# Second attention block: new schedule for loading and splitting the next group's weights, with the low-part subtraction moved from GpSimd to VectorE

A Trainium2 kernel in raw Bass, reviewed for correctness before it was run.

## The reference

~~~python
import numpy as np
import jax
import jax.numpy as jnp
def _softmax(x, axis=-1):
    return jax.nn.softmax(x, axis=axis)
def _gelu(x):
    return jax.nn.gelu(x, approximate=True)
def _silu(x):
    return jax.nn.silu(x)
def _sigmoid(x):
    return jax.nn.sigmoid(x)
def _layernorm(x, axis=-1, eps=1e-05):
    m = jnp.mean(x, axis=axis, keepdims=True)
    v = jnp.var(x, axis=axis, keepdims=True)
    return (x - m) / jnp.sqrt(v + eps)
def _scatter_add(tgt, idx, src, axis=0):
    return tgt.at[idx].add(src)
def _segment_sum(src, seg, n):
    return jax.ops.segment_sum(src, seg, n)
kernel_name = 'mk_sandwich_d1_jaxref_r8_a1e629'
def setup_inputs(seed: int=0):
    np.random.seed(seed)
    _w = jnp.asarray
    def _L0_attn_setup():
        import jax, jax.numpy as jnp
        import numpy as np
        D_MODEL = 256
        N_HEADS = 16
        D_HEAD = D_MODEL // N_HEADS
        key = jax.random.key(seed)
        ks = jax.random.split(key, 5)
        s = 0.02
        return {'x': jax.random.normal(ks[0], (4, 256, D_MODEL), dtype=jnp.float32), 'Wq': jax.random.normal(ks[1], (D_MODEL, D_MODEL), dtype=jnp.float32) * s, 'Wk': jax.random.normal(ks[2], (D_MODEL, D_MODEL), dtype=jnp.float32) * s, 'Wv': jax.random.normal(ks[3], (D_MODEL, D_MODEL), dtype=jnp.float32) * s, 'Wo': jax.random.normal(ks[4], (D_MODEL, D_MODEL), dtype=jnp.float32) * s}
    _L0_attn_in = _L0_attn_setup()
    def _L0_ffn_setup():
        import jax, jax.numpy as jnp
        import numpy as np
        H = 256
        NH = 32
        KVH = 4
        HD = 128
        E = 32
        TOPK = 8
        I = 128
        EPS = 1e-05
        THETA = 10000.0
        def _rmsnorm(x, w, eps=EPS):
            xf = x.astype(jnp.float32)
            var = jnp.mean(xf * xf, axis=-1, keepdims=True)
            return (w * (xf * jax.lax.rsqrt(var + eps))).astype(x.dtype)
        def _rope(x, pos):
            d = x.shape[-1]
            inv_freq = 1.0 / THETA ** (jnp.arange(0, d, 2, dtype=jnp.float32) / d)
            ang = pos.astype(jnp.float32)[:, None] * inv_freq[None, :]
            cos = jnp.cos(ang)[None, :, None, :]
            sin = jnp.sin(ang)[None, :, None, :]
            x1, x2 = jnp.split(x, 2, axis=-1)
            return jnp.concatenate([x1 * cos - x2 * sin, x1 * sin + x2 * cos], axis=-1)
        key = jax.random.key(seed)
        ks = jax.random.split(key, 16)
        s = 0.02
        n = lambda k, shape: jax.random.normal(k, shape, dtype=jnp.float32) * s
        return {'hidden_states': jax.random.normal(ks[0], (1, 64, H), dtype=jnp.float32), 'ln1_w': jnp.ones((H,), jnp.float32), 'ln2_w': jnp.ones((H,), jnp.float32), 'Wq': n(ks[1], (H, NH * HD)), 'Wk': n(ks[2], (H, KVH * HD)), 'Wv': n(ks[3], (H, KVH * HD)), 'Wo': n(ks[4], (NH * HD, H)), 'Wr': n(ks[5], (H, E)), 'expert_bias': jax.random.normal(ks[6], (E,), dtype=jnp.float32) * 0.1, 'Wg': n(ks[7], (E, H, I)), 'Wu': n(ks[8], (E, H, I)), 'Wd': n(ks[9], (E, I, H)), 'Wsg': n(ks[10], (H, I)), 'Wsu': n(ks[11], (H, I)), 'Wsd': n(ks[12], (I, H))}
    _L0_ffn_in = _L0_ffn_setup()
    _d = {'L0_attn_x': _L0_attn_in['x'], 'L0_attn_Wq': _L0_attn_in['Wq'], 'L0_attn_Wk': _L0_attn_in['Wk'], 'L0_attn_Wv': _L0_attn_in['Wv'], 'L0_attn_Wo': _L0_attn_in['Wo'], 'L0_ffn_ln1_w': _L0_ffn_in['ln1_w'], 'L0_ffn_ln2_w': _L0_ffn_in['ln2_w'], 'L0_ffn_Wq': _L0_ffn_in['Wq'], 'L0_ffn_Wk': _L0_ffn_in['Wk'], 'L0_ffn_Wv': _L0_ffn_in['Wv'], 'L0_ffn_Wo': _L0_ffn_in['Wo'], 'L0_ffn_Wr': _L0_ffn_in['Wr'], 'L0_ffn_expert_bias': _L0_ffn_in['expert_bias'], 'L0_ffn_Wg': _L0_ffn_in['Wg'], 'L0_ffn_Wu': _L0_ffn_in['Wu'], 'L0_ffn_Wd': _L0_ffn_in['Wd'], 'L0_ffn_Wsg': _L0_ffn_in['Wsg'], 'L0_ffn_Wsu': _L0_ffn_in['Wsu'], 'L0_ffn_Wsd': _L0_ffn_in['Wsd']}
    _x0 = _d['L0_attn_x']
    _d['L0_attn_x'] = jax.random.normal(jax.random.fold_in(jax.random.key(seed), 1), (4, 256, 256), dtype=_x0.dtype)
    del _x0
    return _d
def reference(L0_attn_x, L0_attn_Wq, L0_attn_Wk, L0_attn_Wv, L0_attn_Wo, L0_ffn_ln1_w, L0_ffn_ln2_w, L0_ffn_Wq, L0_ffn_Wk, L0_ffn_Wv, L0_ffn_Wo, L0_ffn_Wr, L0_ffn_expert_bias, L0_ffn_Wg, L0_ffn_Wu, L0_ffn_Wd, L0_ffn_Wsg, L0_ffn_Wsu, L0_ffn_Wsd):
    def _L0_attn_ref(x, Wq, Wk, Wv, Wo):
        import jax, jax.numpy as jnp
        import numpy as np
        D_MODEL = 256
        N_HEADS = 16
        D_HEAD = D_MODEL // N_HEADS
        B, T, D = x.shape
        H, Dh = (N_HEADS, D_HEAD)
        q = (x @ Wq.T).reshape(B, T, H, Dh).transpose(0, 2, 1, 3)
        k = (x @ Wk.T).reshape(B, T, H, Dh).transpose(0, 2, 1, 3)
        v = (x @ Wv.T).reshape(B, T, H, Dh).transpose(0, 2, 1, 3)
        scale = Dh ** (-0.5)
        scores = jnp.einsum('bhqd,bhkd->bhqk', q, k) * scale
        causal = jnp.tril(jnp.ones((T, T), dtype=bool))
        scores = jnp.where(causal, scores, -jnp.inf)
        attn = jax.nn.softmax(scores, axis=-1)
        out = jnp.einsum('bhqk,bhkd->bhqd', attn, v)
        out = out.transpose(0, 2, 1, 3).reshape(B, T, D)
        return out @ Wo.T
    def _L0_ffn_ref(hidden_states, ln1_w, ln2_w, Wq, Wk, Wv, Wo, Wr, expert_bias, Wg, Wu, Wd, Wsg, Wsu, Wsd):
        import jax, jax.numpy as jnp
        import numpy as np
        H = 256
        NH = 32
        KVH = 4
        HD = 128
        E = 32
        TOPK = 8
        I = 128
        EPS = 1e-05
        THETA = 10000.0
        def _rmsnorm(x, w, eps=EPS):
            xf = x.astype(jnp.float32)
            var = jnp.mean(xf * xf, axis=-1, keepdims=True)
            return (w * (xf * jax.lax.rsqrt(var + eps))).astype(x.dtype)
        def _rope(x, pos):
            d = x.shape[-1]
            inv_freq = 1.0 / THETA ** (jnp.arange(0, d, 2, dtype=jnp.float32) / d)
            ang = pos.astype(jnp.float32)[:, None] * inv_freq[None, :]
            cos = jnp.cos(ang)[None, :, None, :]
            sin = jnp.sin(ang)[None, :, None, :]
            x1, x2 = jnp.split(x, 2, axis=-1)
            return jnp.concatenate([x1 * cos - x2 * sin, x1 * sin + x2 * cos], axis=-1)
        B, S, _ = hidden_states.shape
        resid = hidden_states
        h = _rmsnorm(hidden_states, ln1_w)
        pos = jnp.arange(S)
        q = (h @ Wq).reshape(B, S, NH, HD)
        k = (h @ Wk).reshape(B, S, KVH, HD)
        v = (h @ Wv).reshape(B, S, KVH, HD)
        q = _rope(q, pos)
        k = _rope(k, pos)
        rep = NH // KVH
        k = jnp.repeat(k, rep, axis=2)
        v = jnp.repeat(v, rep, axis=2)
        scores = jnp.einsum('bqhd,bkhd->bhqk', q, k) / jnp.sqrt(jnp.float32(HD))
        causal = jnp.tril(jnp.ones((S, S), dtype=bool))
        scores = jnp.where(causal[None, None], scores, jnp.float32(-1000000000.0))
        attn = jax.nn.softmax(scores, axis=-1)
        o = jnp.einsum('bhqk,bkhd->bqhd', attn, v).reshape(B, S, NH * HD) @ Wo
        x = resid + o
        resid = x
        h = _rmsnorm(x, ln2_w)
        t = h.reshape(-1, H)
        T = t.shape[0]
        router_scores = jax.nn.sigmoid(t @ Wr)
        _, idx = jax.lax.top_k(router_scores + expert_bias[None, :], TOPK)
        w = jnp.take_along_axis(router_scores, idx, axis=1)
        w = w / jnp.sum(w, axis=-1, keepdims=True)
        wfull = jnp.zeros((T, E), jnp.float32).at[jnp.arange(T)[:, None], idx].set(w)
        g = jnp.einsum('th,ehi->tei', t, Wg)
        u = jnp.einsum('th,ehi->tei', t, Wu)
        act = jax.nn.silu(g) * u
        moe = jnp.einsum('tei,te,eih->th', act, wfull, Wd)
        shared = jax.nn.silu(t @ Wsg) * (t @ Wsu) @ Wsd
        return resid + (moe + shared).reshape(B, S, H)
    x = L0_attn_x
    x = x + _layernorm(_L0_attn_ref(_layernorm(x, axis=-1), L0_attn_Wq, L0_attn_Wk, L0_attn_Wv, L0_attn_Wo), axis=-1)
    x = x + _layernorm(_L0_ffn_ref(_layernorm(x, axis=-1), L0_ffn_ln1_w, L0_ffn_ln2_w, L0_ffn_Wq, L0_ffn_Wk, L0_ffn_Wv, L0_ffn_Wo, L0_ffn_Wr, L0_ffn_expert_bias, L0_ffn_Wg, L0_ffn_Wu, L0_ffn_Wd, L0_ffn_Wsg, L0_ffn_Wsu, L0_ffn_Wsd), axis=-1)
    return x
_drawn_inputs = setup_inputs
def setup_inputs(seed=0):
    import zlib
    import numpy as np
    out = dict(_drawn_inputs(seed))
    spreads = {'L0_ffn_ln1_w': (1.0, 0.6), 'L0_ffn_ln2_w': (1.0, 0.6)}
    factors = {'L0_ffn_Wq': 8.0,
     'L0_ffn_Wk': 8.0,
     'L0_ffn_Wr': 8.0,
     'L0_ffn_expert_bias': 8.0,
     'L0_ffn_Wg': 8.0,
     'L0_ffn_Wu': 8.0,
     'L0_ffn_Wd': 8.0,
     'L0_ffn_Wsg': 8.0,
     'L0_ffn_Wsu': 8.0,
     'L0_ffn_Wsd': 8.0}
    for name, (base, spread) in spreads.items():
        noise = np.random.default_rng([zlib.crc32(name.encode()), seed]).standard_normal(out[name].shape)
        drawn = base * np.exp(spread * noise) if base else spread * noise
        out[name] = jnp.asarray(drawn.astype(out[name].dtype))
    for name, factor in factors.items():
        out[name] = (out[name] * factor).astype(out[name].dtype)
    return out
~~~

## The kernel before

This version passed the check below.

Parts that the change does not touch are left out, as marked.

~~~python
from contextlib import ExitStack
import numpy as np
import concourse.bass as bass
from concourse import mybir
F32 = mybir.dt.float32
F32R = mybir.dt.float32r
BF16 = mybir.dt.bfloat16
ALU = mybir.AluOpType
ACT = mybir.ActivationFunctionType
AX = mybir.AxisListType.X
PART = 128
NB, SEQ, D = 4, 256, 256
NC = D // PART
NTT = SEQ // PART
NT = NB * NTT
SLOT = 2 * NC * SEQ
EPS = 1e-5
NEG = -1e30
HPI, PAIRS = 8, 4
PCOLS = PART + SEQ
A_HEADS, A_DH = 16, 16
A_ITS = NB * A_HEADS // HPI
A_QKV = 3 * HPI * A_DH
STACK = 64
KV, DH = 4, 128
B_ITS = NB * KV
B_QKV = HPI * DH + 2 * DH
B_WQ = NC * B_QKV
B_WO = HPI * D
B_W = B_WQ + B_WO
WQUART = B_W // 4
NE, TOPK, FF = 32, 8, 128
EW = 2 * NC * FF + D
def wait(eng, sem, value):
    if isinstance(value, int) and value <= 0:
        return
    eng.wait_ge(sem, value)
def three(nc, out, w_hi, w_lo, m_hi, m_lo, start, stop, skip=False):
    nc.tensor.matmul(out, w_lo, m_hi, start=start, stop=False, skip_group_check=skip)
    nc.tensor.matmul(out, w_hi, m_lo, start=False, stop=False, skip_group_check=skip)
    return nc.tensor.matmul(out, w_hi, m_hi, start=False, stop=stop, skip_group_check=skip)
class Machine:
# ... lines 43 to 51 left out
    def sb(self, name, shape, dt=F32, ctx=None):
        return (ctx or self.ctx).enter_context(self.nc.sbuf_tensor(self.tag + name, shape, dt))
    def sem(self, name, ctx=None):
        return (ctx or self.ctx).enter_context(self.nc.semaphore(self.tag + name))
class Norm:
    LN = (0,)
    RMS = (2,)
    LN_AND_RMS = (0, 1)
    def __init__(self, m, ctx, name, kinds=LN):
        self.m, self.kinds = m, kinds
        K = len(kinds)
# ... lines 63 to 72 left out
    def link(self, instruction):
        self.steps += 1
        instruction.then_inc(self.step, 1)
        return self.steps
    def moments(self, dve, b, tile, arrived=None):
        nc = self.m.nc
        lo, hi = NTT * b, NTT * (b + 1)
# ... lines 80 to 123 left out
class Turn:
    def __init__(self, m, ctx, name, src, dst, banks=(0, 1, 2, 3), weight=None):
        self.m, self.src, self.dst, self.weight, self.banks = m, src, dst, weight, banks
        self.rows_ready = m.sem(name + "_rows_ready", ctx=ctx)
# ... lines 128 to 130 left out
    def bank(self, b):
        return self.m.banks[:, self.banks[b], :].rearrange("p (c t) -> p c t", c=NC)
    def slot(self, b, part, c):
        at = b * SLOT + part * NC * SEQ + c * SEQ
        return self.dst[:, at:at + SEQ]
# ... lines 136 to 152 left out
    def vector(self, dve, b):
# ... lines 154 to 160 left out
        last.then_inc(self.lo_done, 1)
def pipeline(stages, between=None):
    for s in range(NB + max(lag for lag, _ in stages)):
        for lag, stage in stages:
# ... lines 165 to 168 left out
def prepare(m, dram):
    nc = m.nc
    m.tag = "pre_"
    with ExitStack() as ctx:
# ... lines 173 to 209 left out
        def _(pool):
            for buf in (m.ident, m.ident16, m.mask, m.mask_neg):
                nc.gpsimd.memset(buf[:], 0.0).then_inc(zeroed, 1)
            pool.wait_ge(zeroed, 4)
            for buf in (m.ident, m.ident16):
# ... lines 215 to 251 left out
        w_scale = [float(A_DH) ** -0.5, 1.0, 1.0, 1.0]
        def act_weights(act, i):
            act.wait_ge(w_turned, i + 1)
            dst, src = w_views(i, 0)
            nc.scalar.activation(dst, src, ACT.Copy, scale=w_scale[i]).then_inc(w_hi, 1)
        def act_rows(act, b):
            for t in range(NTT * b, NTT * (b + 1)):
# ... lines 259 to 261 left out
        def _(act):
# ... lines 263 to 276 left out
            nc.scalar.activation(m.rope_t[:], w_bank(0), ACT.Copy, scale=-1.0)
        def dve_weights(dve, i):
            dve.wait_ge(w_hi, i + 1)
            dst, src = w_views(i, 1)
            hi, _ = w_views(i, 0)
# ... lines 282 to 299 left out
class Attention:
    DRAIN = 5
    ITS = UNITS = 0
    UNROLL = 1
    LATE_NEXT = False
    POOL_NORMALISES = False
# ... lines 306 to 341 left out
    COPIED = 3
# ... lines 343 to 354 left out
    def bank_free(self, it, n):
        return n - 2 if isinstance(it, int) and it == 0 else n
    def pe_scores(self, pe, it, p, P):
        nc, m = self.m.nc, self.m
# ... lines 359 to 382 left out
    def stage(self, it, p, lag):
        P = PAIRS * it + p - lag
        if isinstance(P, int) and not 0 <= P < PAIRS * self.ITS:
            return None
        return it + (p - lag) // PAIRS, (p - lag) % PAIRS, P
    def early_unit(self, p, units):
        return self.schedule[p][0] if units and self.schedule[p] else None
    def late_unit(self, it, p, units):
        if p == 0:
            known = isinstance(it, int) and not 0 < it < self.ITS
            return None if known or len(self.schedule[-1]) < 2 else (it, self.schedule[-1][1])
        return (it + 1, self.schedule[p - 1][1]) if units and len(self.schedule[p - 1]) > 1 else None
    def slot_pe(self, pe, it, p, units=True):
        if now := self.stage(it, p, 0):
# ... lines 397 to 405 left out
        u = self.early_unit(p, units)
        if u is not None:
            self.pe_unit(pe, it + 1, u)
        if prob := self.stage(it, p, 2):
            self.pe_prob_t(pe, *prob[1:])
        if not self.LATE_NEXT and u is not None and len(self.schedule[p]) > 1:
            self.pe_unit(pe, it + 1, self.schedule[p][1])
    def act_exp(self, act, p, P):
# ... lines 414 to 430 left out
    def slot_act(self, act, it, p, units=True):
# ... lines 432 to 441 left out
        u = self.early_unit(p, units)
        if u is not None:
            self.act_unit(act, it + 1, u)
        if now and p == PAIRS - 1:
            self.act_values(act, it)
        if now and p == PAIRS - 2:
            self.act_weights(act, it)
    def dve_max(self, dve, p, P):
        nc, m = self.m.nc, self.m
# ... lines 451 to 458 left out
    def dve_normalise(self, dve, p, P):
# ... lines 460 to 465 left out
        for h in range(2):
            for t in range(NTT):
                lo, width = t * PART, (t + 1) * PART
                k = 2 * h + t
                row = self.prob[:, p, h, lo:lo + width]
                last = nc.vector.tensor_scalar(row, row, self.rsum[:, p, k:k + 1], None, ALU.mult)
        last.then_inc(self.prob_ready, 1)
    def pool_normalise(self, pool, p, P):
        wait(pool, self.rsum_ready, P + 1)
        rsum = self.rsum[:, p, :].rearrange("p (h t) -> p h t", h=2)
        for t in range(NTT):
            lo, width = t * PART, (t + 1) * PART
            rows = self.prob[:, p, :, lo:lo + width]
            last = self.m.nc.gpsimd.tensor_tensor(
                rows, rows, rsum[:, :, t:t + 1].to_broadcast([PART, 2, width]), ALU.mult)
        last.then_inc(self.prob_ready, 1)
# ... lines 482 to 486 left out
    def dve_add(self, dve, it):
        into = self.m.acc[:, bass.ds(self.batch(it) * (NTT * D), NTT * D)]
        wait(dve, self.w_done, self.projected(it))
        wait(dve, self.y_added, it + 1)
        self.m.nc.vector.tensor_tensor(into, self.m.y_ps[:], into, ALU.add).then_inc(self.y_added, 1)
    def slot_dve(self, dve, it, p, units=True):
# ... lines 493 to 499 left out
        if prob := self.stage(it, p, 3):
            self.dve_prob_t(dve, *prob[1:])
        if late and not self.LATE_NEXT:
            self.dve_unit(dve, *late)
        if before := self.stage(it, p, 1):
# ... lines 505 to 507 left out
        u = self.early_unit(p, units)
        if u is not None:
            self.dve_unit(dve, it + 1, u)
        if now and p == PAIRS - 1:
            self.dve_values(dve, it)
        if p == 0 and not (isinstance(it, int) and it < 2):
            self.dve_add(dve, it - 2)
    def run(self, eng, slot, middles, after=None):
        for it in range(2):
            for p in range(PAIRS):
                slot(eng, it, p)
        for first, last in middles:
            self.splitting = last <= self.ITS - NB
            with eng.Fori(first // self.UNROLL, last // self.UNROLL) as step:
                for k in range(self.UNROLL):
                    self.parity = k
                    for p in range(PAIRS):
                        slot(eng, step * self.UNROLL + k, p)
        for it in range(middles[-1][1], self.ITS):
            for p in range(PAIRS):
                slot(eng, it, p, units=it < self.ITS - 1)
        for k in range(self.DRAIN):
            P = PAIRS * self.ITS + k
            slot(eng, P // PAIRS, P % PAIRS, units=False)
            if after:
                after(k)
class AttentionA(Attention):
    ITS, UNITS = A_ITS, 4
    LATE_NEXT = True
    UNROLL = 2
    POOL_NORMALISES = True
# ... lines 539 to 572 left out
    def pe_unit(self, pe, it, u):
        nc, m = self.m.nc, self.m
        n = self.UNITS * it + u
        if u < NTT:
            self.wait_src(pe, it)
            wait(pe, self.unit_free, self.bank_free(it, n))
            for c in range(NC):
                last = three(nc, self.unit_bank(it, u)[:, 0:A_QKV], self.src(it, 0, c, u), self.src(it, 1, c, u),
                             self.weights(0, c, it % 2), self.weights(1, c, it % 2),
                             c == 0, c == NC - 1)
        else:
            wait(pe, self.stack_ready, NTT * (it + 1))
            wait(pe, self.unit_free, self.bank_free(it, n))
# ... lines 586 to 593 left out
    def pe_queries_t(self, pe, it, p, P):
        nc, m = self.m.nc, self.m
        wait(pe, self.stack_ready, NTT * (it + 1))
        wait(pe, self.qt_ready, P)
        par = it % 2 if isinstance(it, int) else (self.parity + (p == 0)) % 2
        for h in range(2):
            at = (2 * p + h) * PART - (STACK if h else 0)
            for t in range(NTT):
                last = nc.tensor.transpose(m.qt_ps[:, h * SEQ + t * PART:h * SEQ + (t + 1) * PART],
# ... lines 603 to 613 left out
    def pe_values(self, pe, it, p, P):
# ... lines 615 to 620 left out
        for h in range(2):
            head = 2 * p + h
            for k in range(NTT):
                width = SEQ - k * PART
                at = h * SEQ if k == 0 else 2 * SEQ + h * PART
                last = three(nc, m.o_ps[:, k * PART:SEQ],
                             self.v[:, 0, k, head, :], self.v[:, 1, k, head, :],
# ... lines 628 to 630 left out
    def pe_project(self, pe, it, p, P):
# ... lines 632 to 637 left out
        for t in range(NTT):
            last = three(nc, m.y_ps[:, t * D:(t + 1) * D],
                         self.ot[:, 0, t * PART:(t + 1) * PART], self.ot[:, 1, t * PART:(t + 1) * PART],
                         m.a_wo[:, bass.ds(at, D)], m.a_wo[:, bass.ds(at + NC * D, D)], True, True)
        last.then_inc(self.w_done, 1)
    def act_outputs(self, act, it, p, P):
        if p != PAIRS - 1:
            return
        wait(act, self.pv_done, P + 1)
        wait(act, self.w_done, it)
        self.m.nc.scalar.activation(self.ot[:, 0, :], self.m.o_ps[:, 0:SEQ],
                                    ACT.Copy).then_inc(self.o_hi, 1)
# ... lines 650 to 684 left out
    def dve_queries(self, dve, it, p, P):
        pass
    def act_weights(self, act, it):
        pass
    def stack_views(self, it, u):
# ... lines 690 to 695 left out
    def act_unit(self, act, it, u):
# ... lines 697 to 699 left out
        if u < NTT:
# ... lines 701 to 706 left out
            last.then_inc(self.stack_hi, 1)
        else:
            wait(act, self.s_full, 2 * PAIRS * (it - 1))
            nc.scalar.activation(self.keys(it, 2 * (u - NTT), 2 * SEQ), self.unit_bank(it, u)[:],
# ... lines 711 to 726 left out
    def build(self, dram):
# ... lines 728 to 731 left out
        def _(sp):
            def load(it, b):
                if not isinstance(it, int):
                    sp.wait_ge(self.unit_full, self.UNITS * (it - 1) + NTT)
                sp.dma_start(self.src_t[:].bitcast(F32), self.m.act_t[:, bass.ds(b * SLOT, SLOT)].bitcast(F32),
# ... lines 737 to 741 left out
            sp.wait_ge(self.src_loaded, 16 * (self.ITS - self.COPIED))
        @block.gpsimd
        def _(pool):
            nc.gpsimd.memset(m.acc[:], 0.0).then_inc(self.y_added, 1)
            for q in range(4):
                pool.wait_ge(self.w_raw_hi, q + 1)
                at = slice(q * WQUART, (q + 1) * WQUART)
                nc.gpsimd.tensor_tensor(m.b_w[:, B_W:2 * B_W][:, at], m.b_w_raw[:, at],
                                        m.b_w[:, at].bitcast(F32), ALU.subtract)
            self.run(pool, self.slot_pool, middles)
# ... lines 752 to 765 left out
            split_weights(0)
            self.act_unit(act, 0, 0)
            split_weights(1)
            self.act_unit(act, 0, 1)
            self.act_queries(act, 0, 0, 0)
            for u in range(NTT, self.UNITS):
                self.act_unit(act, 0, u)
            split_weights(2)
            split_weights(3)
            self.run(act, self.slot_act, middles)
            for b in range(NB - 1):
                m.norm_a.roots(act, b)
        @block.vector
        def _(dve):
            for u in range(self.UNITS):
                self.dve_unit(dve, 0, u)
            acc = m.acc[:].rearrange("p (t d) -> p t d", t=NT)
            def arrived(t):
                dve.wait_ge(self.y_added, 2 * (t // NTT + 1) + 1)
            def moments(k):
                if k < NB - 1:
                    m.norm_a.moments(dve, k, lambda t: acc[:, t, :], arrived)
            self.run(dve, self.slot_dve, middles, moments)
            for b in range(NB - 1):
                m.norm_a.factors(dve, b)
W_DMAS = 4
def group_weights(m, dram, g):
    q = HPI * DH
    raw_in = m.b_w_raw[:, 0:B_WQ].rearrange("p (c n) -> p c n", c=NC)
    raw_out = m.b_w_raw[:, B_WQ:B_W].rearrange("p (h n) -> p h n", h=HPI)
    wq, wk, wv = (dram[n].rearrange("(c p) n -> p c n", p=PART) for n in ("b_wq", "b_wk", "b_wv"))
    wo = dram["b_wo"].rearrange("(h p) n -> p h n", p=DH)
    return [(raw_in[:, :, 0:q], wq[:, :, bass.ds(g * q, q)]),
            (raw_in[:, :, q:q + DH], wk[:, :, bass.ds(g * DH, DH)]),
            (raw_in[:, :, q + DH:q + 2 * DH], wv[:, :, bass.ds(g * DH, DH)]),
            (raw_out, wo[:, bass.ds(g * HPI, HPI), :])]
class AttentionB(Attention):
    ITS = B_ITS
    STAGES = PAIRS * B_ITS
    POOL_NORMALISES = True
    KV0, KV1, KT = range(3)
    KV_AT = {0: KV0, 1: KV1}
    KT_AT = 3
    ROPE_AT = {1: KV0, 2: KV1}
    SWAPPED = 32
    def __init__(self, m, ctx):
        super().__init__(m, ctx, "b_")
        sb, sem = self.sb, self.sem
        self.w, self.w_raw = m.b_w, m.b_w_raw
        self.qt = sb("qt", [PART, PAIRS, 2, 2 * SEQ], F32R)
        work = sb("work", [PART, 6, 2 * SEQ])
        self.raw, self.swp, self.cos_part = (work[:, 2 * i:2 * i + 2, :] for i in range(3))
        self.k_raw = sb("k_raw", [PART, 2, DH])
        self.k_cos = sb("k_cos", [PART, 2, DH])
        self.k_sin = sb("k_sin", [PART, 2, DH])
        self.k_row = sb("k_row", [PART, NTT, DH])
        self.v_row = sb("v_row", [PART, 2 * NTT * DH])
        self.kt = sb("kt", [PART, 2 * 2 * SEQ], F32R)
        self.v = sb("v", [PART, 2, NTT, DH], F32R)
        self.ot = sb("ot", [PART, 2, 2, 2 * SEQ], F32R)
        self.w_loaded = sem("w_loaded")
        self.w_hi = sem("w_hi")
        self.w_ready = sem("w_ready")
        self.q_full = sem("q_full")
        self.raw_ready = sem("raw_ready")
        self.swapped = [sem(f"swapped{i}") for i in range(2)]
        self.cos_ready = sem("cos_ready")
        self.sin_ready = sem("sin_ready")
        self.q_added = sem("q_added")
        self.kv_full = sem("kv_full")
        self.k_raw_ready = sem("k_raw_ready")
        self.k_cos_ready = sem("k_cos_ready")
        self.k_sin_ready = sem("k_sin_ready")
        self.rotated = sem("rotated")
        self.kt_hi = sem("kt_hi")
        rows = self.prob[:].rearrange("p a h n -> p (a h n)")[:, 0:NT * D]
        self.join = Join(m, ctx, rows.rearrange("p (t d) -> p t d", t=NT))
        rows = work[:].rearrange("p a n -> p (a n)")[:, 0:NT * D].rearrange("p (t d) -> p t d", t=NT)
        self.norm2 = Norm(m, ctx, "rms", Norm.RMS)
        self.turn2 = Turn(m, ctx, "h2", rows, m.act_t, banks=(0, 1, 4, 5), weight=m.lnw[:, 1, :])
        self.e_loaded, self.e_hi = sem("e_loaded"), sem("e_hi")
    @staticmethod
    def batch(it):
        return it % NB
    def w_at(self, it, part, offset, n):
        at = (it // NB % 2) * (2 * B_W) + part * B_W + offset
        return self.w[:, at:at + n]
    def src(self, it, part, c, lo, n):
        at = self.batch(it) * SLOT + part * NC * SEQ + c * SEQ + lo
        return self.m.act_t[:, at:at + n]
    def q_bank(self, P):
        return self.m.o_ps if P == 1 else self.m.pj_ps
    def pe_queries(self, pe, P):
        nc, it, p = self.m.nc, P // PAIRS, P % PAIRS
# ... lines 860 to 863 left out
        for h in range(2):
            out = self.q_bank(P)[:, h * SEQ:(h + 1) * SEQ]
            for c in range(NC):
                at = c * B_QKV + (2 * p + h) * DH
                last = three(nc, out, self.w_at(it, 0, at, DH), self.w_at(it, 1, at, DH),
                             self.src(it, 0, c, 0, SEQ), self.src(it, 1, c, 0, SEQ), c == 0, c == NC - 1)
        last.then_inc(self.q_full, 1)
    def act_raw(self, act, P):
        wait(act, self.q_full, P + 1)
        wait(act, self.swapped[P % 2], self.SWAPPED * (P // 2))
        self.m.nc.scalar.activation(self.raw[:, P % 2, :], self.q_bank(P)[:], ACT.Copy).then_inc(self.raw_ready, 1)
# ... lines 875 to 891 left out
    def pool_rotate(self, pool, P):
        nc = self.m.nc
        wait(pool, self.swapped[P % 2], self.SWAPPED * (P // 2 + 1))
        sin = self.pairs_of(self.swp, P)
        nc.gpsimd.tensor_tensor(sin, sin, self.q_table(1), ALU.mult).then_inc(self.sin_ready, 1)
        wait(pool, self.cos_ready, P + 1)
        wait(pool, self.sin_ready, P + 1)
        total = self.cos_part[:, P % 2, :]
        nc.gpsimd.tensor_tensor(total, total, self.swp[:, P % 2, :], ALU.add).then_inc(self.q_added, 1)
    def act_queries(self, act, P):
        wait(act, self.q_added, P + 1)
# ... lines 903 to 910 left out
    def kv_bank(self, it, u):
        m = self.m
        return m.y_ps if it == 0 and u == self.KV1 else m.qt_ps
    def pe_kv(self, pe, it, u):
        nc = self.m.nc
# ... lines 916 to 959 left out
    def pool_kv(self, pool, it, u):
# ... lines 961 to 963 left out
        wait(pool, self.k_raw_ready, n)
        nc.gpsimd.tensor_tensor(halves(self.k_sin[:, u, :]), halves(self.k_raw[:, u, :])[:, ::-1, :],
                                halves(self.m.rope[:, 3, u, :]), ALU.mult).then_inc(self.k_sin_ready, 1)
        wait(pool, self.k_cos_ready, n)
        wait(pool, self.k_sin_ready, n)
        wait(pool, self.kv_full, 3 * it)
        nc.gpsimd.tensor_tensor(self.k_row[:, u, :], self.k_cos[:, u, :], self.k_sin[:, u, :],
                                ALU.add).then_inc(self.rotated, 1)
    def keys(self, it, part, n):
# ... lines 973 to 1038 left out
        later = m.o_ps[:].rearrange("p (h q) -> p h q", h=2)[:, :, PART:SEQ]
        tail = lambda part: pt(part)[:, 2 * SEQ:2 * PCOLS].rearrange("p (h q) -> p h q", h=2)
        last = three(nc, later, self.v[:, 0, 1, :], self.v[:, 1, 1, :], tail(0), tail(1), False, True)
        last.then_inc(self.pv_done, 1)
    def pe_project(self, pe, it, p, P):
        nc, m = self.m.nc, self.m
        wait(pe, self.o_ready, P + 1)
        if p == 0:
            wait(pe, self.y_added, it)
            wait(pe, self.w_ready, 4 * (it // NB) + 4)
        for h in range(2):
            for t in range(NTT):
                at = h * SEQ + t * PART
                o = lambda part: self.ot[:, p % 2, part, at:at + PART]
                row = B_WQ + (2 * p + h) * D
                last = three(nc, m.y_ps[:, t * D:(t + 1) * D], o(0), o(1), self.w_at(it, 0, row, D),
                             self.w_at(it, 1, row, D), p == 0 and h == 0 and t == 0,
                             p == PAIRS - 1 and h == 1 and t == NTT - 1, skip=True)
        last.then_inc(self.w_done, 1)
    def act_outputs(self, act, it, p, P):
        wait(act, self.pv_done, P + 1)
        wait(act, self.w_done, P - 1)
        self.m.nc.scalar.activation(self.ot[:, p % 2, 0, :], self.m.o_ps[:],
                                    ACT.Copy).then_inc(self.o_hi, 1)
    def dve_outputs(self, dve, it, p, P):
        wait(dve, self.o_hi, P + 1)
        self.m.nc.vector.tensor_tensor(self.ot[:, p % 2, 1, :], self.m.o_ps[:],
                                       self.ot[:, p % 2, 0, :].bitcast(F32),
                                       ALU.subtract).then_inc(self.o_ready, 1)
    def dve_add(self, dve, it):
        at = self.batch(it) * (NTT * D)
        into = self.m.acc[:, at:at + NTT * D]
        wait(dve, self.w_done, PAIRS * (it + 1))
        if it == 0:
            dve.wait_ge(self.join.f_ready, NB)
        wait(dve, self.y_added, it)
        self.m.nc.vector.tensor_tensor(into, self.m.y_ps[:], into, ALU.add).then_inc(self.y_added, 1)
    def quarter(self, it, part=None):
        q = (it % NB) * WQUART
        if part is None:
            return self.w_raw[:, q:q + WQUART]
        at = ((it // NB + 1) % 2) * (2 * B_W) + q + part * B_W
        return self.w[:, at:at + WQUART]
    def act_weights(self, act, it):
        wait(act, self.w_loaded, 16 * W_DMAS * (it // NB + 1))
        wait(act, self.w_done, PAIRS * (it - 2) + 1)
        self.m.nc.scalar.activation(self.quarter(it, 0), self.quarter(it), ACT.Copy).then_inc(self.w_hi, 1)
    def pool_weights(self, pool, it):
        wait(pool, self.w_hi, it + 1)
        self.m.nc.gpsimd.tensor_tensor(self.quarter(it, 1), self.quarter(it),
                                       self.quarter(it, 0).bitcast(F32),
                                       ALU.subtract).then_inc(self.w_ready, 1)
    def more_weights(self, it):
        return it < B_ITS - NB
    def at(self, P):
        return P // PAIRS, P % PAIRS, P
    def runs(self, P):
        return 0 <= P < self.STAGES
    def slot_pe(self, pe, P):
        it, p = P // PAIRS, P % PAIRS
        if self.runs(P):
            self.pe_scores(pe, *self.at(P))
        if it + 1 < self.ITS and p in self.KV_AT:
            self.pe_kv(pe, it + 1, self.KV_AT[p])
        if self.runs(P - 5):
            self.pe_project(pe, *self.at(P - 5))
        if self.runs(P - 4):
            self.pe_values(pe, *self.at(P - 4))
        if it + 1 < self.ITS and p == self.KT_AT:
            self.pe_kv(pe, it + 1, self.KT)
        if self.runs(P + 3):
            self.pe_queries(pe, P + 3)
        if self.runs(P - 2):
            self.pe_prob_t(pe, (P - 2) % PAIRS, P - 2)
    def slot_act(self, act, P):
        it, p = P // PAIRS, P % PAIRS
        if self.runs(P - 3):
            self.act_prob_t(act, (P - 3) % PAIRS, P - 3)
        if self.runs(P + 1):
            self.act_queries(act, P + 1)
        if self.runs(P):
            self.act_exp(act, p, P)
        if it + 1 < self.ITS and p in self.KV_AT:
            self.act_kv(act, it + 1, self.KV_AT[p])
        if self.runs(P - 4):
            self.act_outputs(act, *self.at(P - 4))
        if it + 1 < self.ITS and p == self.KT_AT:
            self.act_kv(act, it + 1, self.KT)
        if self.runs(P + 3):
            self.act_raw(act, P + 3)
        if self.runs(P) and p == PAIRS - 1:
            self.act_values(act, it)
        if p == PAIRS - 2 and self.more_weights(it):
            self.act_weights(act, it)
    def slot_dve(self, dve, P):
        it, p = P // PAIRS, P % PAIRS
        if self.runs(P):
            self.dve_max(dve, p, P)
        if self.runs(P - 3):
            self.dve_prob_t(dve, (P - 3) % PAIRS, P - 3)
        if self.runs(P + 1):
            self.dve_queries(dve, P + 1)
        if self.runs(P - 1):
            self.dve_normalise(dve, (P - 1) % PAIRS, P - 1)
        if it + 1 < self.ITS and p in self.KV_AT:
            self.dve_kv(dve, it + 1, self.KV_AT[p])
        if self.runs(P - 4):
            self.dve_outputs(dve, *self.at(P - 4))
        if it + 1 < self.ITS and p == self.KT_AT:
            self.dve_kv(dve, it + 1, self.KT)
        if self.runs(P + 3):
            self.dve_cos(dve, P + 3)
        if self.runs(P) and p == PAIRS - 1:
            self.dve_values(dve, it)
        if p == 0 and it >= 2:
            self.dve_add(dve, it - 2)
    def slot_pool(self, pool, P):
        it, p = P // PAIRS, P % PAIRS
        if self.runs(P - 1):
            self.pool_normalise(pool, (P - 1) % PAIRS, P - 1)
        if self.runs(P + 2):
            self.pool_rotate(pool, P + 2)
        if it + 1 < self.ITS and p in self.ROPE_AT:
            self.pool_kv(pool, it + 1, self.ROPE_AT[p])
        if p == PAIRS - 1 and self.more_weights(it):
            self.pool_weights(pool, it)
    TAIL = 7
    def slots(self, eng, slot, plan):
        for P in range(self.STAGES + self.TAIL):
            slot(eng, P)
            for stage, b in plan.get(P - self.STAGES, ()):
                stage(b)
    def build(self, dram):
        nc, m = self.m.nc, self.m
        block = self.ctx.enter_context(nc.Block())
        @block.sync
        def _(sp):
            def load_weights(g):
                wait(sp, self.w_ready, 4 * g)
                for dst, src in group_weights(m, dram, g):
                    sp.dma_start(dst, src).then_inc(self.w_loaded, 16)
            load_weights(1)
            for P in range(self.STAGES):
                slot = P - 3
                if slot > 0 and slot % (PAIRS * NB) == 0 and slot // (PAIRS * NB) < KV - 1:
                    load_weights(slot // (PAIRS * NB) + 1)
                self.sp_swap(sp, P)
            sp.wait_ge(self.w_ready, 4 * KV)
            for dst, src in expert_weights(m.e_w_raw, dram, 0):
                sp.dma_start(dst, src).then_inc(self.e_loaded, 16)
        @block.gpsimd
        def _(pool):
            pool.sem_inc(self.w_ready, 4)
            self.join.gpsimd(pool, 0)
            self.join.gpsimd(pool, 1)
            self.pool_kv(pool, 0, self.KV0)
            self.pool_kv(pool, 0, self.KV1)
            self.join.gpsimd(pool, 2)
            self.pool_rotate(pool, 0)
            self.join.gpsimd(pool, 3)
            self.pool_rotate(pool, 1)
            self.slots(pool, self.slot_pool, {})
            pool.wait_ge(self.e_hi, 1)
            nc.gpsimd.tensor_tensor(m.e_w[:, 1, :], m.e_w_raw, m.e_w[:, 0, :].bitcast(F32), ALU.subtract)
        @block.tensor
        def _(pe):
            turn = self.join.turn
            turn.tensor(pe, 0)
            pe.wait_ge(turn.lo_done, 1)
            self.pe_kv(pe, 0, self.KV0)
            turn.tensor(pe, 1)
            self.pe_kv(pe, 0, self.KV1)
            self.pe_queries(pe, 0)
            turn.tensor(pe, 2)
            self.pe_queries(pe, 1)
            turn.tensor(pe, 3)
            self.pe_kv(pe, 0, self.KT)
            self.pe_queries(pe, 2)
            pe.wait_ge(turn.lo_done, NB)
            def turn_h2(b):
                pe.wait_ge(*{0: (self.exp_done, 2 * self.STAGES),
                             1: (self.exp_done, 2 * self.STAGES),
                             2: (self.kt_ready, self.ITS),
                             3: (self.raw_ready, self.STAGES)}[b])
                self.turn2.tensor(pe, b)
            def route(b):
                pe.wait_ge(self.pt_ready, self.STAGES)
                pe.wait_ge(self.turn2.lo_done, b + 1)
                router_scores(m, b)
            self.slots(pe, self.slot_pe, {
                4: ((turn_h2, 0), (turn_h2, 1), (turn_h2, 2), (route, 0)),
                5: ((turn_h2, 3), (route, 1)), 6: ((route, 2),)})
        @block.scalar
        def _(act):
# ... lines 1233 to 1255 left out
            def expert_0(b):
                act.wait_ge(self.e_loaded, 16 * len(expert_weights(m.e_w_raw, dram, 0)))
                act.wait_ge(self.w_done, PAIRS * (self.ITS - NB))
                nc.scalar.activation(m.e_w[:, 0, :], m.e_w_raw, ACT.Copy).then_inc(self.e_hi, 1)
            self.slots(act, self.slot_act, {
# ... lines 1261 to 1287 left out
class Join:
# ... lines 1289 to 1314 left out
    def scalar(self, act):
# ... lines 1316 to 1326 left out
        return ((3, lambda b: self.turn.scalar(act, b)), (2, ffn_input),
                (1, lambda b: self.norm_f.roots(act, b)), (0, attention), (0, last_attention))
    def gpsimd(self, pool, b):
        m, norm = self.m, self.norm_f
        pool.wait_ge(norm.ready, b + 1)
        for t in range(NTT * b, NTT * (b + 1)):
            last = m.nc.gpsimd.tensor_scalar(self.acc[:, t, :], m.x[:, t, :],
                                             norm.factor[:, 0, t:t + 1], norm.shift[:, 0, t:t + 1],
                                             ALU.mult, ALU.add)
# ... lines 1336 to 1345 left out
UP = 2 * NC * FF
def expert_weights(raw, dram, e):
    gu_view = raw[:, 0:UP].rearrange("p (j c i) -> p j c i", j=2, c=NC)
    if isinstance(e, int) and e == 0:
        src = [dram[n].rearrange("(c p) i -> p c i", p=PART) for n in ("wsg", "wsu")]
        down = dram["wsd"]
    else:
        src = [dram[n][bass.ds(e - 1, 1), :, :].rearrange("e (c p) i -> p (e c) i", p=PART)
               for n in ("wg", "wu")]
        down = dram["wd"][bass.ds(e - 1, 1), :, :].rearrange("e p d -> p (e d)")
    return [(gu_view[:, 0, :, :], src[0]), (gu_view[:, 1, :, :], src[1]), (raw[:, UP:EW], down)]
def experts(m, dram):
# ... lines 1358 to 1361 left out
    with ExitStack() as ctx:
# ... lines 1363 to 1400 left out
        UP = 2 * NC * FF
# ... lines 1402 to 1406 left out
        def _(sp):
# ... lines 1408 to 1428 left out
            for b in range(NB):
                if b < NB - 1:
                    sp.wait_ge(added, b + 1)
                else:
                    sp.wait_ge(last_added, 1)
                sp.dma_start(dram["out"].rearrange("b (t p) d -> b p t d", p=PART)[b],
                             m.rows[:, NTT * b:NTT * (b + 1), :]).then_inc(out_done, 16)
            sp.wait_ge(out_done, 16 * NB)
        def pe_up(pe, e, n, par, between=None):
            H = 2 * e + n
# ... lines 1439 to 1449 left out
        def pe_down(pe, e, n, par, first=False, end=False):
            H = 2 * e + n
# ... lines 1452 to 1497 left out
        def act_hidden(act, e, n):
            H = 2 * e + n
# ... lines 1500 to 1502 left out
        def act_expert(act, e, par, k):
            act_silu(act, e, 0)
            if k is not None:
                act_split_up(act, e + 1, 1 - par, k)
            act_split_down(act, e, par)
# ... lines 1508 to 1511 left out
        def _(act):
# ... lines 1513 to 1530 left out
            act_expert(act, NE - 1, 1, NE // 2)
            act_expert(act, NE, 0, None)
            def output(b):
                for t in range(NTT * b, NTT * (b + 1)):
# ... lines 1535 to 1537 left out
        def pool_split_up(pool, e, par):
            wait(pool, up_hi, e + 1)
            nc.gpsimd.tensor_tensor(w[par][:, 1, 0:UP], w_raw[par][:, 0:UP],
                                    w[par][:, 0, 0:UP].bitcast(F32), ALU.subtract).then_inc(up_ready, 1)
        def pool_split_down(pool, e, par):
            wait(pool, dn_hi, e + 1)
            nc.gpsimd.tensor_tensor(w[par][:, 1, UP:EW], w_raw[par][:, UP:EW],
                                    w[par][:, 0, UP:EW].bitcast(F32), ALU.subtract).then_inc(dn_ready, 1)
        def pool_expert(pool, e, par, more=True):
            if more:
                pool_split_up(pool, e + 1, 1 - par)
            pool_split_down(pool, e, par)
        @block.gpsimd
        def _(pool):
            nc.gpsimd.memset(share[0][:], 1.0).then_inc(ones_ready, 1)
            pool.sem_inc(up_ready, 1)
            pool.sem_inc(dn_ready, 1)
# ... lines 1555 to 1560 left out
            for b in range(NB - 1):
                pool.wait_ge(ln_done, b + 1)
                rows = slice(NTT * b, NTT * (b + 1))
                nc.gpsimd.tensor_tensor(m.rows[:, rows, :], m.rows[:, rows, :], m.x[:, rows, :],
                                        ALU.add).then_inc(added, 1)
        def dve_gate(dve, e, n, par):
            H = 2 * e + n
# ... lines 1568 to 1571 left out
        def dve_hidden(dve, e, n):
            H = 2 * e + n
# ... lines 1574 to 1576 left out
        def dve_split(dve, e, n):
            H = 2 * e + n
# ... lines 1579 to 1581 left out
        def dve_expert(dve, e, par, k):
            if k is None:
                wait(dve, ones_ready, 1)
            else:
                wait(dve, share_loaded[par], 16 * k)
            for n in range(2):
# ... lines 1588 to 1617 left out
        def _(dve):
            dve_route(dve)
            dve_expert(dve, 0, 0, None)
            with dve.Fori(0, NE // 2 - 1) as j:
                for k in range(2):
# ... lines 1623 to 1625 left out
            def total(b):
                dve.wait_ge(down_done, steps if b < NB // 2 else steps + 1)
                rows = slice(NTT * b, NTT * (b + 1))
                nc.vector.tensor_tensor(acc[:, rows, :], sums[:, rows, :], acc[:, rows, :],
# ... lines 1630 to 1643 left out
def program(nc, dram):
    with ExitStack() as ctx:
        m = Machine(nc, ctx)
        m.banks = ctx.enter_context(nc.psum_tensor("banks", [PART, 8, 512], F32))
# ... lines 1648 to 1683 left out
_NAMES = {
# ... lines 1685 to 1697 left out
def kernel(**inputs):
# ... lines 1699 to 1702 left out
    for name, source in _NAMES.items():
        a = np.ascontiguousarray(inputs[source])
        arrays["in_" + name] = a
        dram[name] = nc.dram_tensor("in_" + name, a.shape, F32, kind="ExternalInput").ap()
    arrays["rope"] = rope_tables()
    dram["rope"] = nc.dram_tensor("rope", arrays["rope"].shape, F32, kind="ExternalInput").ap()
    dram["gates"] = nc.dram_tensor("gates", (NE, NT * PART), F32, kind="Internal").ap()
    dram["out"] = nc.dram_tensor("out", (NB, SEQ, D), F32, kind="ExternalOutput").ap()
# ... lines 1711 to 1714 left out
~~~

## The change

While one group of heads runs, the next group's weights are loaded and split into a high and a low part, a quarter at a time. The change moves the four splits to fixed early slots (1, 4, 7 and 10 of each sixteen), takes the low-part subtraction off GpSimd and gives it to VectorE one slot later. The waits now follow what each quarter overwrites: query and key/value columns wait for the last query matmul, output columns for the last projection. The raw buffer is free sooner, so the loads of later groups are issued earlier as well.

~~~diff
--- before.py
+++ after.py
@@ -807,8 +807,9 @@
     KV_AT = {0: KV0, 1: KV1}
     KT_AT = 3
     ROPE_AT = {1: KV0, 2: KV1}
     SWAPPED = 32
+    SPLIT_AT = {1: 0, 4: 1, 7: 2, 10: 3}
     def __init__(self, m, ctx):
         super().__init__(m, ctx, "b_")
         sb, sem = self.sb, self.sem
         self.w, self.w_raw = m.b_w, m.b_w_raw
@@ -1080,17 +1081,21 @@
         at = ((it // NB + 1) % 2) * (2 * B_W) + q + part * B_W
         return self.w[:, at:at + WQUART]
     def act_weights(self, act, it):
         wait(act, self.w_loaded, 16 * W_DMAS * (it // NB + 1))
-        wait(act, self.w_done, PAIRS * (it - 2) + 1)
+        wait(act, self.q_full, PAIRS * NB * (it // NB))
+        if it % NB >= 2:
+            wait(act, self.w_done, PAIRS * NB * (it // NB))
         self.m.nc.scalar.activation(self.quarter(it, 0), self.quarter(it), ACT.Copy).then_inc(self.w_hi, 1)
-    def pool_weights(self, pool, it):
-        wait(pool, self.w_hi, it + 1)
-        self.m.nc.gpsimd.tensor_tensor(self.quarter(it, 1), self.quarter(it),
+    def dve_weights(self, dve, it):
+        wait(dve, self.w_hi, it + 1)
+        self.m.nc.vector.tensor_tensor(self.quarter(it, 1), self.quarter(it),
                                        self.quarter(it, 0).bitcast(F32),
                                        ALU.subtract).then_inc(self.w_ready, 1)
-    def more_weights(self, it):
-        return it < B_ITS - NB
+    def quarter_at(self, P):
+        g, slot = P // (PAIRS * NB), P % (PAIRS * NB)
+        split = self.SPLIT_AT.get(slot)
+        return None if split is None or not 0 <= g < KV - 1 else NB * g + split
     def at(self, P):
         return P // PAIRS, P % PAIRS, P
     def runs(self, P):
         return 0 <= P < self.STAGES
@@ -1127,10 +1132,10 @@
         if self.runs(P + 3):
             self.act_raw(act, P + 3)
         if self.runs(P) and p == PAIRS - 1:
             self.act_values(act, it)
-        if p == PAIRS - 2 and self.more_weights(it):
-            self.act_weights(act, it)
+        if (q := self.quarter_at(P)) is not None:
+            self.act_weights(act, q)
     def slot_dve(self, dve, P):
         it, p = P // PAIRS, P % PAIRS
         if self.runs(P):
             self.dve_max(dve, p, P)
@@ -1151,18 +1156,18 @@
         if self.runs(P) and p == PAIRS - 1:
             self.dve_values(dve, it)
         if p == 0 and it >= 2:
             self.dve_add(dve, it - 2)
+        if (q := self.quarter_at(P - 1)) is not None:
+            self.dve_weights(dve, q)
     def slot_pool(self, pool, P):
         it, p = P // PAIRS, P % PAIRS
         if self.runs(P - 1):
             self.pool_normalise(pool, (P - 1) % PAIRS, P - 1)
         if self.runs(P + 2):
             self.pool_rotate(pool, P + 2)
         if it + 1 < self.ITS and p in self.ROPE_AT:
             self.pool_kv(pool, it + 1, self.ROPE_AT[p])
-        if p == PAIRS - 1 and self.more_weights(it):
-            self.pool_weights(pool, it)
     TAIL = 7
     def slots(self, eng, slot, plan):
         for P in range(self.STAGES + self.TAIL):
             slot(eng, P)
@@ -1179,10 +1184,10 @@
                     sp.dma_start(dst, src).then_inc(self.w_loaded, 16)
             load_weights(1)
             for P in range(self.STAGES):
                 slot = P - 3
-                if slot > 0 and slot % (PAIRS * NB) == 0 and slot // (PAIRS * NB) < KV - 1:
-                    load_weights(slot // (PAIRS * NB) + 1)
+                if slot % (PAIRS * NB) == 13 and slot // (PAIRS * NB) < KV - 2:
+                    load_weights(slot // (PAIRS * NB) + 2)
                 self.sp_swap(sp, P)
             sp.wait_ge(self.w_ready, 4 * KV)
             for dst, src in expert_weights(m.e_w_raw, dram, 0):
                 sp.dma_start(dst, src).then_inc(self.e_loaded, 16)
~~~

## The check

The check is the build for the chip, then a run in the instruction-level simulator with its race detector on. The run must end, and the outputs must be finite and agree with the reference within bounds. The ways it can end:

A. it passes
B. a data race: two accesses to the same memory (SBUF, PSUM or DRAM) that nothing orders, a PSUM bank conflict among them
C. a semaphore race: a wait that different increments can meet, or an increment or clear that is not ordered with a wait and can change what the wait sees
D. deadlock or hang: instructions wait on each other for ever, whether the build finds the cycle, the simulator stops, or the run times out
E. NaN or inf turns up in an output or on the way
F. wrong values: finite, but they differ from the reference by more than the check allows
G. a read of memory that was never written or still holds another tile's data, or an access out of bounds
H. the build refuses the kernel: no space, an operand or instruction that the hardware rules do not allow, or a check of the builder such as low-precision accumulation
I. the chip stops the program with an error

## The review, before the run

**Load schedule on SP (least trust).** The raw buffer `w_raw` is single, and each `load_weights(g)` writes all of it with four DMAs.

The old test began with `slot > 0 and`. The new one is `slot % (PAIRS * NB) == 13 and slot // (PAIRS * NB) < KV - 2`, with `slot = P - 3`, `PAIRS * NB = 16` and `KV - 2 = 2`. The trips work out as follows:

- P = 0: slot = -3. In Python `-3 % 16` is 13 and `-3 // 16` is -1, so the test holds and `load_weights(1)` runs.
- P = 16: slot = 13, so `load_weights(2)` runs.
- P = 32: slot = 29, so `load_weights(3)` runs.
- P = 48: slot = 45, quotient 2, so no load.

The explicit `load_weights(1)` before the loop is still there, so group 1 is loaded twice, back to back. The guard `wait(sp, self.w_ready, 4 * g)` asks for 4 both times, and Pool's `sem_inc(self.w_ready, 4)` meets both. SP never waits on `w_loaded` between the loads. DMAs 5 to 8 therefore write the same bytes as DMAs 1 to 4 while those may be in flight. The Trainium skill (DMA: Bandwidth & Descriptors) says that sharing a queue or engine does not order two DMAs' writes; only the completion semaphore does. This is an unordered write against write, even though the data is equal.

**`w_loaded` counts.** After the double load, the total is 128 instead of 64.

- Quarter 0 of group 1 waits for `16 * W_DMAS * 1 = 64`, which any mix of the eight DMAs can meet. ACT's and VectorE's reads of `quarter(it)` are then unordered with the second set of writes.
- For group 2 the wait is 128, met before `load_weights(2)` is issued at P = 16. ACT at slot 17 may split stale or half-written raw data.
- For group 3 the wait is 192, met by group 2's load.

Without a detector, wrong weights would be possible.

**Reuse of the double buffer `w`: safe.** Quarters are 1152 wide and `B_WQ` is 2560, so quarters 0 and 1 hold only query/key/value columns. The previous group's last queries run at PE slot 16g-4, after its last key/value matmuls at 16g-7. `q_full >= 16g` therefore covers both. Quarters 2 and 3 hold output columns, and `w_done >= 16g` covers the last projection at slot 16g+4. For g = 0 both waits are zero, and that half had no reader in this block.

**`w_ready` from two engines: safe.** VectorE's first increment depends on `w_hi`, then on `w_loaded`, then on SP's wait for 4, then on Pool's increment of 4. The order is fixed. The total is 4 + 12 = 16, which matches `sp.wait_ge(self.w_ready, 4 * KV)`. Quarters still finish in order 0 to 3.

**Reuse of raw for groups 2 and 3: safe as to readers.** `load_weights(2)` waits for 8 and `load_weights(3)` for 12. Each subtraction follows ACT's read through `w_hi`.

**Deadlock: none found.** SP at P = 16 waits for VectorE slot 11, which needs ACT slot 10. Neither needs swap 16, which Pool first uses at slot 14. At P = 32 it waits for VectorE slot 27, and swap 32 is first used at slot 30. ACT slot 23 needs `w_done` 16 from PE slot 20. The doubled load only adds to `w_loaded`.

**Coverage.** `quarter_at` gives 0 to 11 exactly once each on ACT, and one slot later on VectorE. It returns None for negative P and for g = 3.

**Operands and numerics: safe.** The VectorE subtraction has the same form as `dve_outputs`, but with both inputs in SBUF: two SBUF inputs are allowed, both from partition 0, and the values are unchanged.

**Not visible.** What `b_w`'s second half aliases is not shown. The first split moves from slot 2 to slot 1, a small risk.

The double load is certain. The doubt is whether the detector names the overlapping DMA writes or the ambiguous wait on `w_loaded`. The writes come first.

A 2%, B 66%, C 22%, D 2%, E 1%, F 5%, G 1%, H 1%, I 0%

Forecast: B.

## The result

The version failed with a data race.

~~~text
RaceCondition: Single-core race (core 0)
WRITE(b_w_raw) without proper synchronization with prior op WRITE(b_w_raw) that updates b_w_loaded to 16, but this WRITE only waited on b_w_loaded >= 0. Both are SDMA packets (numbered per (queue, engine) ring, over the whole run, in the order their producers registered them): prior is packets on HWDGE queue of SP (qSPDynamicHW) engines 0,1,2,3,4,5,6,7,8,9,10,11,12,13,14,15 (#22 on engine 0); current is packets on HWDGE queue of SP (qSPDynamicHW) engines 0,1,2,3,4,5,6,7,8,9,10,11,12,13,14,15 (#26 on engine 0): same ring (engine 0), but no packet from #22 up to (not including) #26 carries DMB o [cut]
Prior Instruction I-2848 :  SP DMACopy wait:S[b_w_ready]>=4 out=[dt.float32@b_w_raw_set:[[4608, 128], [1280, 2], [1, 1024]]] in=[dt.float32@in_b_wq_set+1024:[[4096, 128], [524288, 2], [1, 1024]]] queue=qSPDynamicHW mode=Copy oob_is_err=True cce_op=AluOpType.bypass single_packet=False ant_dge_precooked=True  update:S[b_w_loaded]+=16
Current Instruction I-2853 :  SP DMACopy wait:S[b_w_ready]>=4 out=[dt.float32@b_w_raw_set:[[4608, 128], [1280, 2], [1, 1024]]] in=[dt.float32@in_b_wq_set+1024:[[4096, 128], [524288, 2], [1, 1024]]] queue=qSPDynamicHW mode=Copy oob_is_err=True cce_op=AluOpType.bypass single_packet=False ant_dge_precooked=True  update:S[b_w_loaded]+=16
~~~

## The repair

A later version passed the same check. Against the failing version:

~~~diff
--- before.py
+++ after.py
@@ -1179,19 +1179,19 @@
         @block.sync
         def _(sp):
             def load_weights(g):
                 wait(sp, self.w_ready, 4 * g)
                 for dst, src in group_weights(m, dram, g):
                     sp.dma_start(dst, src).then_inc(self.w_loaded, 16)
             load_weights(1)
             for P in range(self.STAGES):
                 slot = P - 3
-                if slot % (PAIRS * NB) == 13 and slot // (PAIRS * NB) < KV - 2:
+                if slot > 0 and slot % (PAIRS * NB) == 13 and slot // (PAIRS * NB) < KV - 2:
                     load_weights(slot // (PAIRS * NB) + 2)
                 self.sp_swap(sp, P)
             sp.wait_ge(self.w_ready, 4 * KV)
             for dst, src in expert_weights(m.e_w_raw, dram, 0):
                 sp.dma_start(dst, src).then_inc(self.e_loaded, 16)
         @block.gpsimd
         def _(pool):
             pool.sem_inc(self.w_ready, 4)
             self.join.gpsimd(pool, 0)
~~~

## Why

**The fault.** The change rewrites SP's load test as `if slot % (PAIRS * NB) == 13 and slot // (PAIRS * NB) < KV - 2:` and drops the old `slot > 0 and`. The lines around it stay: `load_weights(1)` before the loop, and `slot = P - 3` inside it.

On the first trip P is 0, so `slot` is -3. With `PAIRS * NB` equal to 16, Python gives `-3 % 16 == 13` and `-3 // 16 == -1`. Since -1 is below `KV - 2`, which is 2, the test holds. The call is `load_weights(-1 + 2)`, which is `load_weights(1)` a second time.

In the version before, the residue tested was 0. The slots -3, -2 and -1 have residues 13, 14 and 15, so there the guard only kept out slot 0 at P = 3. Moving the residue to 13 made the guard necessary for P = 0, and the same edit removed it.

**How the message comes about.** Each call issues the four DMAs of `group_weights` into the single buffer `m.b_w_raw`. The only wait is `wait(sp, self.w_ready, 4 * g)`, which is 4 in both calls and is met by Pool's `pool.sem_inc(self.w_ready, 4)`. Nothing on SP waits for `w_loaded` between them.

The message shows this pair. Both instructions write the same pattern of `b_w_raw` and read `in_b_wq_set+1024`. That offset is `g * q` with g = 1 and `q = HPI * DH = 1024`, so both are group 1's query columns. They are packets #22 and #26 on engine 0 of one ring, four apart, as the four DMAs of a call would make them. Both carry `wait:S[b_w_ready]>=4`. The first write updates `b_w_loaded` to 16, and the second "only waited on b_w_loaded >= 0".

**A second consequence of the same line.** The extra call also adds 64 to `w_loaded`. ACT waits for `16 * W_DMAS * (it // NB + 1)`: 64, 128 and 192 for groups 1, 2 and 3. With two loads of group 1 the count can reach 128 before `load_weights(2)` is issued at P = 16. Group 2's load then brings it to 192, so from there each wait can be met one load too early. The run stopped at the first race, so it does not show what the checker would have said about these waits.

**The repair.** It puts back `slot > 0 and` and changes nothing else. At P = 0 the test is now false. It holds only at P = 16 (slot 13, group 2) and P = 32 (slot 29, group 3); at P = 48 the quotient is already 2.

Each group is loaded once, and `w_loaded` ends its three loads at 64, 128 and 192, as ACT's waits assume. Two loads of the raw buffer are now ordered through consumers. `load_weights(2)` waits for `w_ready` 8, which needs VectorE's four subtractions, each after ACT's `w_hi`, each after `w_loaded` 64. This removes the second write and does not merely quiet the detector.

All other lines of the change stay in the passing version: `SPLIT_AT`, `quarter_at`, the new waits in `act_weights`, the move to `dve_weights` and the earlier loads of groups 2 and 3. Apart from the new residue 13, which made the guard necessary at P = 0, they have no part in the failure shown.

## On a chip

It could do harm, though no chip run is shown. The two overlapping loads carry equal bytes from the same source, but by the code the `w_loaded` waits for groups 2 and 3 can be met one load early, so ACT could split old or half-written weights. The Trainium skill (DMA: Bandwidth & Descriptors) states that DMAs on one queue do not order each other's writes, and that only the full completion increment means the data has landed.

## The review in hindsight

The review named both the cause and the letter. The deciding step was to work the new test out for the first trip instead of only for the trips it was written for: "P = 0: slot = -3. In Python `-3 % 16` is 13 and `-3 // 16` is -1, so the test holds and `load_weights(1)` runs." It then checked what stood between the two calls and found that the guard "asks for 4 both times", which is the `wait:S[b_w_ready]>=4` on both instructions of the message.

It also followed the doubled increments into ACT's later waits. Its remaining doubt lay between the overlapping writes and the ambiguous wait, and it put the writes first, as the run did. The open point about what the second half of `b_w` aliases did no damage: the repaired version passed with the earlier splits in place.

## What to carry to other kernels

When a loop test uses `%` and `//` on an index with an offset, work out the trips where the index is negative: Python wraps -3 to residue 13 of 16, so a changed residue can start to match there. When a bounds guard disappears in such an edit, list every trip that now fires and compare the number of calls with the semaphore totals that other engines wait for. A second DMA into the same bytes must be ordered after the first one's completion, even if both sit on one queue and carry equal data.
